# A change to a kernel

A Trainium2 kernel in raw Bass. Each change is traced through the code before it is run; then its result is given, and at the end why.

## The inputs

From the reference program:

~~~python
kernel_name = 'mk_cond_resid_d1_seqx_r2_324d77'
_drawn_inputs = setup_inputs
def setup_inputs(seed: int=0):
    np.random.seed(seed)
    _w = jnp.asarray
    def _rec_inputs():
        import jax
        import jax.numpy as jnp
        _rk = jax.random.key(seed)
        x = 7.22e-05 + 1 * jax.random.normal(jax.random.fold_in(_rk, 1), (16, 512, 1024), jnp.float32)
        _lenS = 512 - jax.random.randint(jax.random.fold_in(_rk, 7), (16,), 0, max(1, 512 // 4) + 1, jnp.int32)
        _lenS2 = 512 - jax.random.randint(jax.random.fold_in(_rk, 8), (16,), 0, max(1, 512 // 4) + 1, jnp.int32)
        cond_2048 = jax.random.bernoulli(jax.random.fold_in(_rk, 11), 0.5063, (16, 1024)).astype(jnp.float32)
        return (x, cond_2048)
    x, cond_2048 = _rec_inputs()
    def _L0_cond_setup():
        import jax, jax.numpy as jnp
        import numpy as np
        NH = 8
        NEG = -1e+30
        key = jax.random.key(seed)
        k1, k2, k3, k4 = jax.random.split(key, 4)
        B, D, T = (4, 512, 1024)
        x = jax.random.normal(k1, (B, D, T), dtype=jnp.float32)
        mask = jax.random.randint(k2, (B, T), 0, 2).astype(jnp.float32)
        lim = float(np.sqrt(6.0 / (D + D)))
        Wq = jax.random.uniform(k3, (D, D), dtype=jnp.float32, minval=-lim, maxval=lim)
        Wo = jax.random.uniform(k4, (D, D), dtype=jnp.float32, minval=-lim, maxval=lim)
        return {'x': x, 'mask': mask, 'Wq': Wq, 'Wo': Wo}
    _L0_cond_all = _L0_cond_setup()
    _L0_cond_in = {k: v for k, v in _L0_cond_all.items() if k in ('Wq', 'Wo')}
    del _L0_cond_all
    return {'x': x, 'cond_2048': cond_2048, 'L0_cond_Wq': _L0_cond_in['Wq'], 'L0_cond_Wo': _L0_cond_in['Wo']}
def setup_inputs(seed=0):
    import zlib
    import numpy as np
    out = dict(_drawn_inputs(seed))
    spreads = {}
    factors = {}
    for name, (base, spread) in spreads.items():
        noise = np.random.default_rng([zlib.crc32(name.encode()), seed]).standard_normal(out[name].shape)
        drawn = base * np.exp(spread * noise) if base else spread * noise
        out[name] = jnp.asarray(drawn.astype(out[name].dtype))
    for name, factor in factors.items():
        out[name] = (out[name] * factor).astype(out[name].dtype)
    return out
~~~

## The kernel

This version passes the check below. Parts that the changes do not touch are left out, as marked.

~~~python
from contextlib import ExitStack
import concourse.bass as bass
from concourse import mybir
P = 128
F32 = mybir.dt.float32
F32R = mybir.dt.float32r
BF16 = mybir.dt.bfloat16
F16 = mybir.dt.float16
I32 = mybir.dt.int32
ALU = mybir.AluOpType
ACT = mybir.ActivationFunctionType
AX = mybir.AxisListType
HEADS = 8
DK = 64
PAIRS = HEADS // 2
NEG = -1e30
SLOTS = 4
OPA, OPB, OPY, OPX = range(4)
PAIR_STEPS = [
    ((0, 0), (0, 1), "proj", (2, 1)), ((0, 3), (0, 4), "proj", (3, 0)), ((1, 0), (1, 1), "proj", (3, 1)),
    ((1, 3), (1, 4), "out", 0), ((2, 0), (2, 1), "out", 1), ((2, 3), (2, 4), "out", 2), ((3, 0), (3, 1), "out", 3),
    ((3, 3), (3, 4), "out", 4),
    ((4, 3), (4, 3), "proj", (4, 0)), ((4, 4), (4, 4), "proj", (4, 1)), ((5, 3), (5, 4), "proj", (5, 0)),
    ((6, 0), (6, 1), "proj", (5, 1)), ((7, 0), (7, 1), "proj", (6, 0)), ((7, 3), (7, 4), "w", 0)]
V_STEPS = {1: ((0, 2, 1), (0, 3, 0)), 2: ((4, 0, 0), (4, 0, 1)), 3: ((5, 0, 0), (5, 1, 0)), 4: ((6, 3, 0), (6, 4, 0))}
XT_STEPS = [(1, 2, 1), (2, 2, 1), (3, 2, 1), (4, 1, 0), (4, 2, 1)]
XBAR_STEP = (6, 2, 1)
MT_AT = 1
CTX_HIGH_AT = {(0, 4): 3, (4, 1): 0, (4, 4): 1, (6, 4): 2}
CTX_LOW_AT = {(1, 1, 0): 3, (4, 4, 0): 0, (5, 1, 0): 1, (7, 1, 0): 2}
RECIPROCAL_AT = [(2, 1), (2, 1), (2, 1), (2, 1)]
SCALE_AT = [(3, 0), (3, 1)]
MASKED_AT = [(0, 0), (0, 1)]
WO_HIGH_AT = [(0, 3), (0, 4), (1, 0), (1, 1)]
WO_LOW_AT = [(1, 3), (1, 4), (2, 0), (2, 1)]
ADD_W_AT = [(0, 0), (0, 1), (0, 3), (0, 4), (1, 0)]
SCATTER_TAIL_AT = [(1, 1), (1, 3), (1, 4), (2, 0), (2, 1)]
GATHER_TAIL_AT = [(2, 3), (2, 4), (3, 0), (3, 1), (3, 3)]
SCATTER_AT = [(3, 4), (4, 0), (4, 1), (5, 0), (5, 1)]
TAIL_SUM_AT = [(4, 3), (4, 4), (5, 2), (5, 3), (5, 4)]
GATHER_AT = [(6, 0), (6, 1), (6, 3), (6, 4), (7, 0)]
SUM_AT = [(7, 1), (7, 2), (7, 3), (7, 4)]
FIRST_SUM_AT = [(0, 0), (0, 1), (0, 3), (0, 4)]
HOT_ROW_AT = [(0, 0), (0, 3), (1, 0), (1, 2), (1, 3), (1, 4), (2, 0), (2, 2), (2, 3), (2, 4), (3, 0), (3, 2), (3, 3), (3, 4)]
ORDER_AT = [(0, 1), (0, 4), (1, 1), (1, 3), (1, 4), (2, 0), (2, 1), (2, 3), (2, 4), (3, 0), (3, 1), (3, 3), (3, 4), (4, 0)]
FULL_PROJ_AT = [(0, 3), (1, 3), (2, 3), (4, 2), (4, 3), (5, 3), (6, 3), (7, 3)]
FULL_PROJ = [(2, 1), (3, 0), (3, 1), (4, 0), (4, 1), (5, 0), (5, 1), (6, 0)]
FULL_OUT_AT = [(0, 5), (0, 5), (0, 6), (0, 6), (0, 7), (0, 7), (1, 1), (1, 3)]
class Form:
    def __init__(self, name, NT, R, T, NP, NA, split):
        self.name, self.NT, self.R, self.T = name, NT, R, T
        self.C = NT * R
        self.H = self.C // 2
        self.NTALL = -(-T // R)
        self.RL = T - R * (self.NTALL - 1)
        self.NTAIL = self.NTALL - NT
        self.NB = 3 if split else 2
        self.NP, self.NA = NP, NA
        self.split = split
        self.values_at = {2: [(1, k) for k in range(NT)]} if split else \
            {k: [(0, k - 1) if k else (1, NT - 1)] for k in range(NT)}
    def rows(self, k):
        return self.RL if k == self.NTALL - 1 else self.R
def misc_jobs(form, has_prev, has_next):
    NT = form.NT
    table = {(h, k): [] for h in range(HEADS) for k in range(NT)}
    def whole(part, name, arg, at):
        table[at].append((part, name, arg, None))
    def in_chunks(name, arg, first, last):
        if first == last:
            table[first] += [(0, name, arg, (0, 1)), (1, name, arg, (2, 3))]
        else:
            table[first] += [(0, name, arg, (0,)), (1, name, arg, (1,))]
            table[last] += [(0, name, arg, (2,)), (1, name, arg, (3,))]
    if form.split:
# ... lines 76 to 78 left out
        for pair, places in V_STEPS.items():
            if pair < PAIRS or has_next:
                for i, (h, k, part) in enumerate(places):
                    whole(part, "V", (pair, i), (h, k))
        for first, last, name, arg in PAIR_STEPS:
            if (has_prev if name == "out" else name == "w" or arg[0] < PAIRS or has_next):
                in_chunks(name, arg, first, last)
        if has_next:
# ... lines 87 to 98 left out
    for h in range(HEADS):
        if h % 2 == 1 and (h < 7 or has_next):
            whole(0, "V", ((h + 1) // 2, 0), (h, 0))
            whole(0, "V", ((h + 1) // 2, 1), (h, 1))
# ... lines 103 to 120 left out
def pool_jobs(form, has_prev, has_next, has_third):
    NT, NTAIL = form.NT, form.NTAIL
# ... lines 123 to 156 left out
def masked_at(form):
    return MASKED_AT if form.split else [(2, 4)]
# ... lines 159 to 171 left out
def front_jobs(form):
    return ([("xT", k, -1) for k in range(form.NT)] + [("proj", (0, 0), 0), ("proj", (0, 1), 0)]
            + [("V", (0, 0), 0), ("V", (0, 1), 0), ("proj", (1, 0), 0)]
            + ([("order", 1, 0)] if form.split else []) + [("proj", (1, 1), 0)]
            + [("proj", (2, 0), 0), ("mT", 0, 0)])
def tail_jobs(form):
    return [("L", -1, 0)] + [("out", k, 0) for k in range(form.NT)]
def with_banks(form):
    def bankless(name):
        return form.split and name == "mT"
    def give(job, back, at, two_back):
        name, arg = job
        if bankless(name):
            return None, None, at, two_back
        return at % 2, two_back[-2], at + 1, [two_back[-1], (name, arg, back)]
    def give_list(jobs, at, two_back):
        out = []
        for name, arg, back in jobs:
            bank, before, at, two_back = give((name, arg), back, at, two_back)
            out.append((name, arg, bank, before))
        return out, at, two_back
    def give_table(table, at, two_back):
        out, banks = {}, {}
        for step, jobs in table.items():
            out[step] = []
            for part, name, arg, chunks in jobs:
                before = None
                if chunks is None or chunks[0] == 0:
                    banks[name, arg], before, at, two_back = give((name, arg), 0, at, two_back)
                ends = chunks is None or chunks[-1] == 3
                out[step].append((part, name, arg, chunks, banks[name, arg], before, ends))
        return out, at, two_back
    def one_later(two_back):
        return [(name, arg, back - 1) for name, arg, back in two_back]
# ... lines 206 to 211 left out
    last, at, end = give_table(tables[2], at, one_later(end))
    tail, _, _ = give_list(tail_jobs(form), at, one_later(end))
    return front, first, mid, last, tail
def at_least(eng, sem, value):
    if not isinstance(value, int) or value > 0:
        eng.wait_ge(sem, value)
def wait_alone(eng, sem, value, passed):
    if not isinstance(value, int) or value > 0:
        eng.wait_ge(sem, value)
        eng.sem_inc(passed, 1)
def attention_kernel(nc, x_rows, mask_t, wq, wqT, woT, out_rows, B, T, D):
    KD = D // P
    TT = T // P
    forms = [Form("small", 5, 108, T, 8, 2, True), Form("middle", 5, 116, T, 7, 2, True),
             Form("full", 8, 128, T, 2, 1, False)]
    SCALE = float(DK) ** -0.5
    with ExitStack() as ctx:
        def sb(name, shape, dt, stack=ctx):
            return stack.enter_context(nc.sbuf_tensor(name, shape, dt))
        def psum(name, shape, dt):
            return ctx.enter_context(nc.psum_tensor(name, shape, dt))
        def sem(name):
            return ctx.enter_context(nc.semaphore(name))
        ST = [psum(f"scores{i}", [P, 512], F32) for i in range(3)]
        MX = [psum(f"max_scores{i}", [P, 512], F32) for i in range(2)]
        CT = psum("ctx_psum", [P, 512], F32)
        MB = [psum(f"misc{i}", [P, 512], F32) for i in range(2)]
        G = sb("G", [P, KD, D], F32)
        identR = sb("identR", [P, P], F32R)
        ones64 = sb("ones64", [P, DK], F32)
        tiny = sb("tiny", [P, 1], F32)
# ... lines 243 to 246 left out
        pos = sb("pos", [P, TT, B], F32)
        tokid = sb("tokid", [P, TT, B], F32)
        sems = {n: sem(n) for n in (
            "wqT_loaded loaded mask_loaded consts_made iotas_made consts_cast mask_cast counted pos_step pos_done g_made g_kept "
            "place_step onehots_made perm_made idx_made jidx_made ops_cleared").split()}
        wqT_loaded, loaded, mask_loaded, consts_made, iotas_made, consts_cast, mask_cast, counted, pos_step, pos_done, g_made, \
            g_kept, place_step, onehots_made, perm_made, idx_made, jidx_made, ops_cleared = sems.values()
        s_ready, mx_ready, pv_done = sem("s_ready"), sem("mx_ready"), sem("pv_done")
        xT_ready, xbar_ready, w_ready = sem("xT_ready"), sem("xbar_ready"), sem("w_ready")
        proj_ready, v_ready, mT_ready = sem("proj_ready"), sem("v_ready"), sem("mT_ready")
        l_ready, out_ready = sem("l_ready"), sem("out_ready")
        exp_done, xT_kept, hi_done, v_kept = sem("exp_done"), sem("xT_kept"), sem("hi_done"), sem("v_kept")
        xbar_kept, w_kept, ct_kept = sem("xbar_kept"), sem("w_kept"), sem("ct_kept")
        whi_done, ctx_hi_done = sem("whi_done"), sem("ctx_hi_done")
        mx_red, mcol_done, mrow_done, lo_done = sem("mx_red"), sem("mcol_done"), sem("mrow_done"), sem("lo_done")
        ctx_done, xv_done, xsum_step, masks_made = sem("ctx_done"), sem("xv_done"), sem("xsum_step"), sem("masks_made")
        out_step, out_done, rsum_done = sem("out_step"), sem("out_done"), sem("rsum_done")
        recip_step, xlo_done, ctx_lo_done = sem("recip_step"), sem("xlo_done"), sem("ctx_lo_done")
        wlo_done = sem("wlo_done")
        pacc_step, tail_added = sem("pacc_step"), sem("tail_added")
        sp_passed, pool_passed = sem("sp_passed"), sem("pool_passed")
        put_max_ops = [sem(f"put_max_ops{i}") for i in range(SLOTS)]
        put_score_ops = [sem(f"put_score_ops{i}") for i in range(SLOTS)]
        mrow_put = [sem(f"mrow_put{i}") for i in range(2)]
        gathered = [[sem(f"gathered_{p}_{i}") for i in range(max(f.NTALL for f in forms))] for p in ("even", "odd")]
        scattered = [sem(f"scattered{i}") for i in range(max(f.NTALL for f in forms))]
        start = ExitStack()
        ident = sb("ident", [P, P], F32, start)
# ... lines 275 to 284 left out
        for f, t in zip(forms, tensors):
            own = ExitStack()
            def keep(name, shape, dt, stack=own, t=t, f=f):
                t[name] = sb(f"{f.name}_{name}", shape, dt, stack)
# ... lines 289 to 297 left out
            def place_tables(stage, t=t, f=f):
                batches = 1 if f.split else B
                tables = ExitStack()
                for where, name, shape, dt in (
                        ("early", "hot_tile_f", [P, TT, B, f.NTALL], F32), ("early", "jh", [P, TT, B], F32),
                        ("early", "jl", [P, TT, B], F32), ("early", "tileno", [P, f.NTALL], F32),
                        ("early", "tileno_i", [P, f.NTALL], I32), ("early", "rowno", [P, f.R], F32),
                        ("early", "rowno_i", [P, f.R], I32), ("early", "jidx_i", [P, f.NTALL], I32),
                        ("early", "boff_i", [P, B, f.NTALL], I32), ("early", "boff", [P, B, f.NTALL], F32),
                        ("early", "hot_tile", [P, TT, batches, f.NTALL], F16), ("early", "hot_row", [P, TT, batches, f.R], F16),
                        ("late", "late_jl", [P, TT, B], F32), ("late", "late_rowno", [P, f.R], F32),
                        ("late", "late_boff", [P, B, f.NTALL], F32), ("late", "late_hot_tile", [P, TT, B, f.NTALL], F16),
                        ("late", "late_hot_row", [P, 2, TT, f.R], F16)):
                    if where == stage:
                        t[name] = sb(f"{f.name}_{name}", shape, dt, tables)
                tables.close()
            if f.split:
                late_tables.append(place_tables)
            else:
                place_tables("early")
            keep("ops", [P, SLOTS, 4, f.C], F32R)
            keep("H", [P, 2, f.C], F32R)
            keep("L", [P, 2, f.C], F32R)
            keep("V", [P, 2, f.NT, P], F32)
            if f.split:
                place_tables("early")
            keep("Pt", [P, f.NP, 2, f.H], F32)
            keep("Pacc", [P, f.NA, 2, f.H], F32)
            if not f.split:
                keep("ctxraw", [P, f.H], F32)
            keep("rsum", [P, f.H], F32)
            keep("w", [P, D], F32)
            keep("xbarT", [P, KD], F32)
            if f.split:
                keep("woT_hi", [P, KD, D], F32R)
            keep("xsum", [P, D], F32)
            keep("xv", [P, f.NA, D], F32)
            keep("mxp", [P, 2, f.NT, 2], F32)
            keep("mcol", [P, 2, f.NT], F32)
            keep("mrow", [f.NT, 2, f.R], F32R)
            if f.split:
                keep("wqT_hi", [P, KD, D], F32R)
                keep("wqT_lo", [P, KD, D], F32R)
                keep("xcT_lo", [P, KD, f.C], F32R)
                keep("woT_lo", [P, KD, D], F32R)
                keep("ctx", [P, 2, f.C], F32)
                keep("ctxT", [P, KD, f.C], F32R)
                keep("ctxT_lo", [P, KD, f.C], F32R)
            else:
                over = ExitStack()
                sb("under_wq", [P, KD, f.C - D], F32, over)
                wq_sb = sb("wq_sb", [P, KD, D], F32, over)
                over.close()
                keep("ctxT", [P, KD, f.C], F32)
                for place_late in late_tables:
                    place_late("late")
                wqT_sb = sb("wqT_sb", [P, KD, D], F32, own)
                woT_sb = sb("woT_sb", [P, KD, D], F32, own)
            own.close()
        def tokens(f, t, b, k):
            return t["xg"][:f.R, b % f.NB, k, :] if k < f.NT else t["xtail"][:f.rows(k), k - f.NT, :]
        block = ctx.enter_context(nc.Block())
        plans = [with_banks(f) for f in forms]
        def run_batches(eng, form, plan, batch, tail):
            front, first, mid, last, tail_plan = plan
            batch(0, 0, first, False, True)
            for b in range(1, B - 1):
                batch(b, b % 2, mid, True, True)
            batch(B - 1, 1, last, True, False)
            tail(tail_plan)
        def fitting_form(eng, body):
            eng.wait_ge(pos_done, 2)
            n = eng.value_load(n_max_i[0:1, 0:1], min_val=0, max_val=T)
            with eng.If(n <= forms[0].C):
                body(forms[0], tensors[0], plans[0])
            with eng.Else():
                with eng.If(n <= forms[1].C):
                    body(forms[1], tensors[1], plans[1])
                with eng.Else():
                    body(forms[2], tensors[2], plans[2])
        @block.sync
        def _(sp):
# ... lines 380 to 382 left out
            def body(f, t, plan):
                NT, R = f.NT, f.R
                def copy_operands(s, h):
                    slot, r0, stage = h % SLOTS, DK * (h % 2), (h // 2) % 2
                    hi = t["H"][r0:r0 + DK, stage, :]
                    lo = t["L"][r0:r0 + DK, stage, :]
                    wait_alone(sp, lo_done, s - h % 2 + 2, sp_passed)
                    wait_alone(sp, s_ready, 2 * NT * (s - SLOTS + 1), sp_passed)
                    for op, half, src in ((OPA, 0, hi), (OPA, 1, lo), (OPB, 0, hi), (OPB, 1, hi), (OPY, 0, hi),
                                          (OPX, 0, lo)):
                        sp.dma_start(t["ops"][DK * half:DK * half + DK, slot, op, :].bitcast(F32),
                                     src.bitcast(F32)).then_inc(
                                       put_max_ops[slot] if op in (OPA, OPB) else put_score_ops[slot], 16)
                def put_max_row(s, h):
                    wait_alone(sp, mrow_done, s + 1, sp_passed)
                    sp.dma_start(t["ops"][DK:DK + 1, h % SLOTS, OPX, :].bitcast(F32).rearrange("o (k r) -> o k r", r=R),
                                 t["mrow"][:, h % 2, :].bitcast(F32)).then_inc(mrow_put[h % 2], 16)
# ... lines 400 to 404 left out
                def batch(b, par, table, has_prev, has_next):
                    for h in range(HEADS):
                        s = HEADS * b + h
                        if h < HEADS - 3 or has_next:
                            copy_operands(s + 3, h + 3)
                        if h < HEADS - 1 or has_next:
                            put_max_row(s + 1, h + 1)
# ... lines 412 to 414 left out
        def _(pool):
# ... lines 416 to 427 left out
            def body(f, t, plan):
                NT, R, NTALL, NTAIL = f.NT, f.R, f.NTALL, f.NTAIL
# ... lines 430 to 433 left out
                def gather(b, k):
                    if k == 0 and b > 0:
                        pool.wait_ge(idx_made, b + 1 if f.split else 2)
                    at_least(pool, scattered[k], 16 * (b + 1 - (f.NB if k < NT else 1)))
                    r = f.rows(k)
                    nc.gpsimd.indirect_dma_start(
                        out=tokens(f, t, b, k), out_offset=None, in_=x_rows,
                        in_offset=bass.IndirectOffsetOnAxis(ap=t["idx"][:r, b, k:k + 1], axis=0),
                    ).then_inc(gathered[b % 2][k], 16)
                def scatter(b, k):
                    if k < NT:
                        wait_alone(pool, out_done, NT * b + k + 1, pool_passed)
                    else:
                        wait_alone(pool, tail_added, NTAIL * b + k - NT + 1, pool_passed)
                    r = f.rows(k)
                    nc.gpsimd.indirect_dma_start(
                        out=out_rows, in_=tokens(f, t, b, k), in_offset=None,
                        out_offset=bass.IndirectOffsetOnAxis(ap=t["idx"][:r, b, k:k + 1], axis=0),
                    ).then_inc(scattered[k], 16)
                def add_w(b, i):
                    if i == 0:
                        at_least(pool, w_kept, b + 1)
                        at_least(pool, xsum_step, (NTALL - 1) * (b + 1))
                    r, xk = f.rows(NT + i), tokens(f, t, b, NT + i)
                    nc.gpsimd.tensor_tensor(xk, xk, t["w"][:r, :], ALU.add).then_inc(tail_added, 1)
                def job(name, ahead, arg, b):
                    if name == "scatter":
                        scatter(b + ahead, arg)
                    elif name == "gather":
                        gather(b + ahead, arg)
                    elif name == "add_w":
                        add_w(b + ahead, arg)
                    elif name == "sum_tokens":
                        sum_tokens(b + ahead, arg)
                    elif name == "wo_low":
                        wo_low(arg)
                def wo_low(c):
                    pool.wait_ge(whi_done, 2 + c)
                    nc.gpsimd.tensor_tensor(t["woT_lo"][:, c], woT_sb[:, c], t["woT_hi"][:, c].bitcast(F32),
                                            ALU.subtract).then_inc(wlo_done, 1)
                def sum_tokens(b, k):
                    acc, r = t["xsum"], f.rows(k)
                    pool.wait_ge(gathered[b % 2][k], 16 * (b // 2 + 1))
                    if k == 1:
                        at_least(pool, xbar_ready, b)
                        pool.wait_ge(gathered[b % 2][0], 16 * (b // 2 + 1))
                        other = tokens(f, t, b, 0)
                    else:
                        pool.wait_ge(xsum_step, (NTALL - 1) * b + k - 1)
                        other = acc[:r]
                    nc.gpsimd.tensor_tensor(acc[:r], other, tokens(f, t, b, k), ALU.add).then_inc(xsum_step, 1)
                def add_tile(s, h, k):
                    acc, p0 = t["Pacc"][:R, h % f.NA], (NT * s + k) % f.NP
                    if k == 1:
                        at_least(pool, l_ready, s - f.NA + 1)
                        other = t["Pt"][:R, (NT * s) % f.NP]
                    else:
                        pool.wait_ge(pacc_step, (NT - 1) * s + k - 1)
                        other = acc
                    pool.wait_ge(exp_done, 2 * (NT * s + k) + 2)
                    nc.gpsimd.tensor_tensor(acc, other, t["Pt"][:R, p0], ALU.add).then_inc(pacc_step, 1)
# ... lines 495 to 503 left out
                def batch(b, par, table, has_prev, has_next):
                    jobs = pool_jobs(f, has_prev, has_next, b + 2 < B)
                    for h in range(HEADS):
                        for k in range(NT):
                            if k > 0:
                                add_tile(HEADS * b + h, h, k)
                            for name, ahead, arg in jobs[h, k]:
                                job(name, ahead, arg, b)
                def tail(jobs):
                    for i in range(NTAIL):
                        add_w(B - 1, i)
                        scatter(B - 1, NT + i)
                    for i in range(NT):
                        scatter(B - 1, i)
                    for i in range(NTALL):
                        pool.wait_ge(scattered[i], 16 * B)
# ... lines 520 to 522 left out
        def _(act):
            act.wait_ge(consts_made, 8)
            def body(f, t, plan):
                NT, R, C, H = f.NT, f.R, f.C, f.H
                def keep_G(k, bank):
                    act.wait_ge(g_made, k + 1)
                    nc.scalar.copy(G[:, k, :], bank[:, 0:D]).then_inc(g_kept, 1)
                def wo_high(c):
                    if c == 0:
                        act.wait_ge(loaded, 32)
                        act.wait_ge(idx_made, 2)
                    nc.scalar.copy(t["woT_hi"][:, c], woT_sb[:, c]).then_inc(whi_done, 1)
                act.wait_ge(consts_cast, 1)
                if not f.split:
                    for k in range(KD):
                        keep_G(k, MB[k % 2])
                    act.wait_ge(idx_made, 2)
                zero, one = identR[DK:P, 0:1].bitcast(F32), identR[DK:DK + 1, DK:DK + 1].bitcast(F32)
                nc.scalar.copy(t["ops"][DK:P, :, OPX, :],
                               zero.unsqueeze(2).to_broadcast([DK, SLOTS, C])).then_inc(ops_cleared, 1)
                nc.scalar.copy(t["ops"][DK:P, :, OPY, :],
                               zero.unsqueeze(2).to_broadcast([DK, SLOTS, C])).then_inc(ops_cleared, 1)
                act.wait_ge(ops_cleared, 2)
                nc.scalar.copy(t["ops"][DK:DK + 1, :, OPY, :],
                               one.unsqueeze(2).to_broadcast([1, SLOTS, C])).then_inc(ops_cleared, 1)
                if f.split:
                    act.wait_ge(wqT_loaded, 16)
                    nc.scalar.copy(t["wqT_hi"][:], wqT_sb[:]).then_inc(whi_done, 1)
                def job(name, arg, bank, b, par):
                    if name == "xT":
                        act.wait_ge(xT_ready, NT * (b + 1) + arg + 1)
                        at_least(act, proj_ready, 2 * PAIRS * (b + 1))
                        nc.scalar.copy(t["xcT"][:, :, R * arg:R * arg + R],
                                       MB[bank][:, 0:KD * R].rearrange("p (c r) -> p c r", c=KD)).then_inc(xT_kept, 1)
                        if arg + f.NA < NT:
                            zero_masked(b + 1, arg + f.NA)
                    elif name == "xbar":
                        act.wait_ge(xbar_ready, b + 1)
                        at_least(act, w_ready, b)
                        nc.scalar.copy(t["xbarT"][:], MB[bank][:, 0:KD]).then_inc(xbar_kept, 1)
                    elif name == "w":
                        act.wait_ge(w_ready, b + 1)
                        at_least(act, out_done, NT * b)
                        at_least(act, tail_added, f.NTAIL * b)
                        nc.scalar.copy(t["w"][:], MB[bank][:, 0:D]).then_inc(w_kept, 1)
                    elif name == "proj":
                        g, half = arg
                        p = PAIRS * b + g
                        act.wait_ge(proj_ready, 2 * p + half + 1)
                        at_least(act, lo_done, 2 * p - 2)
                        for slot in ((2 * g) % SLOTS, (2 * g + 1) % SLOTS):
                            at_least(act, put_max_ops[slot], 64 * (2 * b + g // 2))
                            at_least(act, put_score_ops[slot], 32 * (2 * b + g // 2))
                        at_least(act, v_ready, 2 * p - 2)
                        cols = slice(half * H, half * H + H)
                        nc.scalar.copy(t["H"][:, g % 2, cols], MB[bank][:, 0:H]).then_inc(hi_done, 1)
                    elif name == "V":
                        g, part = arg
                        p = PAIRS * b + g
                        n = min(4, NT - 4 * part)
                        act.wait_ge(v_ready, 2 * p + part + 1)
                        at_least(act, pv_done, NT * (2 * p - 2))
                        nc.scalar.copy(t["V"][:R, g % 2, 4 * part:4 * part + n, :],
                                       MB[bank][:R, 0:n * P].rearrange("r (k c) -> r k c", k=n)).then_inc(v_kept, 1)
                def keep_sums(s, bank):
                    act.wait_ge(l_ready, s + 1)
                    at_least(act, ctx_done, s)
                    nc.scalar.activation(t["rsum"][:], MB[bank][:, 0:H], ACT.Identity,
                                         bias=tiny[:, 0:1]).then_inc(rsum_done, 1)
                def max_row(h, b, s, bank):
                    act.wait_ge(mT_ready, s + 1)
                    at_least(act, mrow_put[h % 2], 16 * ((HEADS // 2) * b + h // 2))
                    row = CT[:NT, H:H + R] if f.split else MB[bank][:NT, 0:R]
                    nc.scalar.copy(t["mrow"][:, h % 2, :], row).then_inc(mrow_done, 1)
                def keep_ctx(s, h):
                    act.wait_ge(pv_done, NT * (s + 1))
                    at_least(act, ctx_done, s)
                    nc.scalar.copy(t["ctxraw"][:], CT[:, 0:H]).then_inc(ct_kept, 1)
                def ctx_high(b, pair):
                    act.wait_ge(ctx_done, HEADS * b + 2 * pair + 2)
                    if b == 0 and pair == 0:
                        act.wait_ge(wlo_done, 1 + KD)
                        act.wait_ge(idx_made, B)
                    at_least(act, out_ready, NT * b)
                    nc.scalar.copy(t["ctxT"][:, pair, :], t["ctx"][:, pair % 2, :]).then_inc(ctx_hi_done, 1)
                def zero_masked(b, k):
                    act.wait_ge(gathered[b % 2][k], 16 * (b // 2 + 1))
                    if b == 0 and k == 0:
                        act.wait_ge(masks_made, 3)
                    at_least(act, xT_ready, NT * b + k + 1 - f.NA)
                    nc.scalar.mul(t["xv"][:R, (NT * b + k) % f.NA, :], tokens(f, t, b, k),
                                  t["valid"][:R, b, k:k + 1]).then_inc(xv_done, 1)
# ... lines 615 to 666 left out
                def tail(jobs):
                    if not f.split:
                        keep_ctx(HEADS * B - 1, HEADS - 1)
                    keep_sums(HEADS * B - 1, jobs[0][2])
                    if f.split:
                        ctx_high(B - 1, PAIRS - 1)
# ... lines 673 to 675 left out
        def _(dve):
# ... lines 677 to 680 left out
            dve.wait_ge(consts_made, 8)
            nc.vector.tensor_copy(identR[:], ident[:]).then_inc(consts_cast, 1)
            dve.wait_ge(counted, 1)
            nc.vector.tensor_copy(cnt[:].rearrange("p t b -> p (t b)"), ST[0][:, 0:TT * B]).then_inc(pos_step, 1)
# ... lines 685 to 699 left out
            def body(f, t, plan):
                NT, R, C, H, NTALL = f.NT, f.R, f.C, f.H, f.NTALL
# ... lines 702 to 719 left out
                def hot_tiles(hot_tile):
                    hot_f = t["hot_tile_f"][:].rearrange("p t b i -> p (t b) i")
                    nc.vector.tensor_tensor(hot_f, t["tileno"][:].unsqueeze(1).to_broadcast(hot_shape), flat(t["jh"]),
                                            ALU.is_equal).then_inc(place_step, 1)
                    dve.wait_ge(place_step, NTALL + 4 + 4 * f.split)
                    nc.vector.tensor_tensor(hot_tile[:].rearrange("p t b i -> p (t b) i"), hot_f, flat(tokid),
                                            ALU.mult).then_inc(onehots_made, 1)
                def first_hot_tiles():
                    shape = [P, TT, NTALL]
                    nc.vector.tensor_tensor(t["hot_tile_f"][:, :, 0], t["tileno"][:].unsqueeze(1).to_broadcast(shape),
                                            t["jh"][:, :, 0].unsqueeze(2).to_broadcast(shape), ALU.is_equal).then_inc(place_step, 1)
                    dve.wait_ge(place_step, NTALL + 4)
                    nc.vector.tensor_tensor(t["hot_tile"][:, :, 0], t["hot_tile_f"][:, :, 0],
                                            tokid[:, :, 0].unsqueeze(2).to_broadcast(shape), ALU.mult).then_inc(onehots_made, 1)
                def hot_rows(tt):
                    nc.vector.tensor_tensor(t["hot_row"][:, tt, 1:], t["rowno"][:].unsqueeze(1).to_broadcast([P, B - 1, R]),
                                            t["jl"][:, tt, 1:].unsqueeze(2).to_broadcast([P, B - 1, R]),
                                            ALU.is_equal).then_inc(onehots_made, 1)
                def move_tables():
                    dve.wait_ge(wlo_done, 1)
                    for name in ("jl", "rowno", "boff"):
                        nc.vector.tensor_copy(t["late_" + name][:], t[name][:]).then_inc(place_step, 1)
                def hot_row_of(b):
                    if b == 1:
                        dve.wait_ge(place_step, NTALL + 8)
                    at_least(dve, perm_made, b - 1)
                    nc.vector.tensor_tensor(t["late_hot_row"][:, b % 2], t["late_rowno"][:].unsqueeze(1).to_broadcast([P, TT, R]),
                                            t["late_jl"][:, :, b].unsqueeze(2).to_broadcast([P, TT, R]),
                                            ALU.is_equal).then_inc(onehots_made, 1)
                def idx_of(b, bank):
                    dve.wait_ge(perm_made, b + 1)
                    nc.vector.tensor_tensor(t["idx"][:R, b], MB[bank][:R, 0:NTALL], t["late_boff"][:R, b],
                                            ALU.add).then_inc(idx_made, 1)
# ... lines 753 to 766 left out
                def reduce_max(s, h, m):
                    dve.wait_ge(mx_ready, 2 * NT * s + m + 1)
                    nc.vector.tensor_reduce(t["mxp"][:R, h % 2, m // 2, m % 2:m % 2 + 1], MX[m % 2][:R, 0:H], AX.X,
                                            ALU.max).then_inc(mx_red, 1)
                    if m == 2 * NT - 1:
                        dve.wait_ge(mx_red, 2 * NT * (s + 1))
                        at_least(dve, mT_ready, s - 1)
                        nc.vector.tensor_reduce(t["mcol"][:R, h % 2, :], t["mxp"][:R, h % 2], AX.X, ALU.max,
                                                negate=True).then_inc(mcol_done, 1)
                def job(name, arg, bank, b, par, s):
                    if name == "proj":
# ... lines 778 to 781 left out
                        nc.vector.tensor_tensor(t["L"][:, g % 2, cols], MB[bank][:, 0:H],
                                                t["H"][:, g % 2, cols].bitcast(F32), ALU.subtract).then_inc(lo_done, 1)
                    elif name == "order":
                        idx_of(arg, bank)
                    elif name == "out":
                        finish_tile(b - 1, arg, bank)
                    elif name == "xT" and f.split:
                        dve.wait_ge(xT_kept, NT * (b + 1) + arg + 1)
                        cols = slice(R * arg, R * arg + R)
                        nc.vector.tensor_tensor(t["xcT_lo"][:, :, cols],
                                                MB[bank][:, 0:KD * R].rearrange("p (c r) -> p c r", c=KD),
                                                t["xcT"][:, :, cols].bitcast(F32), ALU.subtract).then_inc(xlo_done, 1)
                def reciprocal(s, quarter):
                    dve.wait_ge(rsum_done, s + 1)
                    cols = slice(H * quarter // 4, H * (quarter + 1) // 4)
                    nc.vector.reciprocal(t["rsum"][:, cols], t["rsum"][:, cols]).then_inc(recip_step, 1)
                def ctx_low(b, pair):
                    dve.wait_ge(ctx_hi_done, PAIRS * b + pair + 1)
                    nc.vector.tensor_tensor(t["ctxT_lo"][:, pair, :], t["ctx"][:, pair % 2, :],
                                            t["ctxT"][:, pair, :].bitcast(F32), ALU.subtract).then_inc(ctx_lo_done, 1)
# ... lines 802 to 820 left out
                def alone(name, arg, b, par, h):
                    if name == "reciprocal":
                        reciprocal(HEADS * b + h, arg)
                    elif name == "scale":
                        if h < 0:
                            scale(HEADS * b + h, HEADS + h, b - 1, 1 - par, arg)
                        else:
                            scale(HEADS * b + h, h, b, par, arg)
                    elif name == "ctx_low":
                        ctx_low(b - 1 if arg == PAIRS - 1 else b, arg)
                def finish_tile(b, k, bank):
                    xk = tokens(f, t, b, k)
                    dve.wait_ge(out_ready, NT * b + k + 1)
                    dve.wait_ge(w_kept, b + 1)
                    nc.vector.scalar_tensor_tensor(out=xk, in0=MB[bank][:R, 0:D],
                                                   scalar=t["valid"][:R, b, k:k + 1], in1=xk, op0=ALU.mult,
                                                   op1=ALU.add).then_inc(out_step, 1)
                    dve.wait_ge(out_step, NT * b + k + 1)
                    nc.vector.scalar_tensor_tensor(out=xk, in0=t["w"][:R, :], scalar=t["inv"][:R, b, k:k + 1],
                                                   in1=xk, op0=ALU.mult, op1=ALU.add).then_inc(out_done, 1)
# ... lines 841 to 886 left out
                def tail(jobs):
                    for name, arg, bank, before in jobs:
                        job(name, arg, bank, B, B % 2, HEADS * B - 1)
                        if name == "L":
                            for quarter in range(4):
                                alone("reciprocal", quarter, B, B % 2, -1)
                            for half in range(2):
                                alone("scale", half, B, B % 2, -1)
                            if f.split:
                                alone("ctx_low", PAIRS - 1, B, B % 2, -1)
# ... lines 897 to 899 left out
        def _(pe):
# ... lines 901 to 909 left out
            def body(f, t, plan):
                NT, R, C, H, NTALL = f.NT, f.R, f.C, f.H, f.NTALL
                def order(b, bank, col):
                    for tt in range(TT):
                        last = nc.tensor.matmul(bank[:R, col], t["hot_row"][:, tt, b, :], t["hot_tile"][:, tt, b, :],
                                                start=(tt == 0), stop=(tt == TT - 1))
                    last.then_inc(perm_made, 1)
                def late_order(b, bank):
                    pe.wait_ge(onehots_made, 3 + b)
                    for tt in range(TT):
                        last = nc.tensor.matmul(bank[:R, 0:NTALL], t["late_hot_row"][:, b % 2, tt, :],
                                                t["late_hot_tile"][:, tt, b, :], start=(tt == 0), stop=(tt == TT - 1))
                    last.then_inc(perm_made, 1)
# ... lines 923 to 925 left out
                def make_G(k, bank, rows):
                    for m in rows:
                        last = nc.tensor.matmul(bank[:, 0:D], wq_sb[:, m, P * k:P * k + P], woT_sb[:, m, :],
                                                start=(m == 0), stop=(m == KD - 1))
                    if m == KD - 1:
                        last.then_inc(g_made, 1)
# ... lines 932 to 943 left out
                def tile_cols(i):
                    return slice(R * i, R * i + R)
                def half_cols(i):
                    return slice(H * i, H * i + H)
                def pair_cols(i):
                    return slice(P * i, P * i + P)
                def max_scores(s, s4, h, m):
                    ops = t["ops"][:, h % SLOTS]
                    if m == 0:
                        pe.wait_ge(put_max_ops[h % SLOTS], 64 * (s4 + 1))
                    at_least(pe, mx_red, 2 * NT * s + m - 1)
                    nc.tensor.matmul(MX[m % 2][:R, 0:H], ops[:, OPA, tile_cols(m // 2)], ops[:, OPB, half_cols(m % 2)],
                                     start=True, stop=True).then_inc(mx_ready, 1)
                def scores(s, s2, h, k):
# ... lines 958 to 962 left out
                    for half in range(2):
# ... lines 964 to 966 left out
                        at_least(pe, exp_done, 2 * NT * (s - h) + last_user + 1)
                        nc.tensor.matmul(banks[half][:R, 0:H], ops[:, OPA, tile_cols(k)], ops[:, OPB, half_cols(half)],
                                         start=True, stop=False)
                    for half in range(2):
                        nc.tensor.matmul(banks[half][:R, 0:H], ops[:, OPY, tile_cols(k)], ops[:, OPX, half_cols(half)],
                                         start=False, stop=True).then_inc(s_ready, 1)
                def times_values(s, p, h, k):
# ... lines 974 to 978 left out
                    for half in range(2):
                        pe.wait_ge(exp_done, 2 * (NT * s + k) + half + 1)
                        last = nc.tensor.matmul(CT[DK * half:DK * half + DK, 0:H],
                                                t["V"][:R, (h // 2) % 2, k, DK * (h % 2):DK * (h % 2) + DK],
                                                t["Pt"][:R, (NT * s + k) % f.NP, half, :],
                                                start=(k == 0), stop=(k == NT - 1))
                    last.then_inc(pv_done, 1)
                def bank_left(name, arg, b):
                    if name == "xT":
                        at_least(pe, xlo_done if f.split else xT_kept, NT * (b + 1) + arg + 1)
                    elif name == "xbar":
                        at_least(pe, xbar_kept, b + 1)
                    elif name == "w":
                        at_least(pe, w_kept, b + 1)
                    elif name == "order":
                        at_least(pe, idx_made, arg + 1)
                    elif name == "proj":
                        at_least(pe, lo_done, 2 * (PAIRS * b + arg[0]) + arg[1] + 1)
                    elif name == "V":
                        at_least(pe, v_kept, 2 * (PAIRS * b + arg[0]) + arg[1] + 1)
                    elif name == "mT":
                        at_least(pe, mrow_done, HEADS * b + arg + 1)
                    elif name == "L":
                        at_least(pe, rsum_done, HEADS * b + arg + 1)
                    elif name == "out":
                        at_least(pe, out_step, NT * (b - 1) + arg + 1)
                def product(out, left, left_whole, left_at, right, right_whole, right_at, c):
                    if not f.split:
                        return nc.tensor.matmul(out, left_whole[left_at], right_whole[right_at],
                                                start=(c == 0), stop=(c == KD - 1))
                    lefts = [t[n] for n in ((left + "_hi", left + "_lo") if left == "wqT" else (left, left + "_lo"))]
                    rights = [t[n] for n in ((right + "_hi", right + "_lo") if right == "woT" else (right, right + "_lo"))]
                    for i, (a, z) in enumerate(((0, 0), (0, 1), (1, 0))):
                        last = nc.tensor.matmul(out, lefts[a][left_at], rights[z][right_at],
                                                start=(c == 0 and i == 0), stop=(c == KD - 1 and i == 2))
                    return last
                def job(name, arg, bank, before, b, par, s, chunks=range(KD)):
                    mb = None if bank is None else MB[bank]
                    if before and chunks[0] == 0:
                        bank_left(before[0], before[1], b + before[2])
                    if name == "xT":
                        pe.wait_ge(xv_done, NT * (b + 1) + arg + 1)
                        for c in range(KD):
                            last = nc.tensor.transpose(mb[:, R * c:R * c + R], t["xv"][:R, (NT * (b + 1) + arg) % f.NA, P * c:P * c + P],
                                                       identR[:R, :R].bitcast(F32))
                        last.then_inc(xT_ready, 1)
                    elif name == "order":
                        late_order(arg, mb)
                    elif name == "xbar":
                        pe.wait_ge(xsum_step, (NTALL - 1) * (b + 1))
                        for c in range(KD):
                            last = nc.tensor.matmul(mb[:, c:c + 1], t["xsum"][:R, P * c:P * c + P], mean_col[:R, :],
                                                    start=True, stop=True)
                        last.then_inc(xbar_ready, 1)
                    elif name == "w":
                        if chunks[0] == 0:
                            pe.wait_ge(xbar_kept, b + 1)
                        for c in chunks:
                            last = nc.tensor.matmul(mb[:, 0:D], t["xbarT"][:, c:c + 1].to_broadcast([P, P]), G[:, c, :],
                                                    start=(c == 0), stop=(c == KD - 1))
                        if c == KD - 1:
                            last.then_inc(w_ready, 1)
                    elif name == "proj":
                        g, half = arg
                        if chunks[0] == 0:
                            pe.wait_ge(xlo_done if f.split else xT_kept, NT * (b + g // PAIRS + 1))
                        for c in chunks:
                            last = product(mb[:, 0:H], "wqT", wqT_sb, (slice(None), c, pair_cols(g % PAIRS)),
                                           "xcT", t["xcT"], (slice(None), c, half_cols(half)), c)
                        if c == KD - 1:
                            last.then_inc(proj_ready, 1)
                    elif name == "V":
                        g, part = arg
                        pe.wait_ge(lo_done, 2 * (PAIRS * b + g) + 2)
                        for i in range(min(4, NT - 4 * part)):
                            cols = tile_cols(4 * part + i)
                            nc.tensor.matmul(mb[:R, P * i:P * i + P], t["H"][:, g % 2, cols], identR[:],
                                             start=True, stop=False)
                            last = nc.tensor.matmul(mb[:R, P * i:P * i + P], t["L"][:, g % 2, cols], identR[:],
                                                    start=False, stop=True)
                        last.then_inc(v_ready, 1)
                    elif name == "mT":
                        pe.wait_ge(mcol_done, s + 1)
                        if f.split:
                            at_least(pe, ctx_done, s - 2)
                            at_least(pe, mrow_done, s)
                        row = CT[:NT, H:H + R] if f.split else mb[:NT, 0:R]
                        nc.tensor.transpose(row, t["mcol"][:R, arg % 2, :], identR[:R, :R].bitcast(F32)).then_inc(mT_ready, 1)
                    elif name == "L":
                        pe.wait_ge(pacc_step, (NT - 1) * (s + 1))
                        for half in range(2):
                            last = nc.tensor.matmul(mb[DK * half:DK * half + DK, 0:H], ones64[:R, :],
                                                    t["Pacc"][:R, arg % HEADS % f.NA, half, :], start=True, stop=True)
                        last.then_inc(l_ready, 1)
                    elif name == "out":
                        if chunks[0] == 0:
                            pe.wait_ge(ctx_lo_done if f.split else ctx_done, (PAIRS if f.split else HEADS) * b)
                            if f.split and b == 1 and arg == 0:
                                pe.wait_ge(wlo_done, 1 + KD)
                        for c in chunks:
                            last = product(mb[:R, 0:D], "ctxT", t["ctxT"],
                                           (slice(None), c, tile_cols(arg)),
                                           "woT", woT_sb, (slice(None), c, slice(None)), c)
                        if c == KD - 1:
                            last.then_inc(out_ready, 1)
                for (name, arg, bank, before), (_, _, b) in zip(plan[0], front_jobs(f)):
                    if before:
                        bank_left(*before)
                    if f.split and (name, arg) == ("proj", (0, 0)):
                        pe.wait_ge(wlo_done, 1)
                    if name == "mT":
# ... lines 1090 to 1093 left out
                    job(name, arg, bank, None, b, b % 2, 0)
                    if f.split and name == "xT" and arg < KD:
                        make_G(1, MX[1], (arg,))
                for m in range(2 * NT):
# ... lines 1098 to 1104 left out
                def misc(jobs, b, par, s, part):
                    for at, name, arg, chunks, bank, before, ends in jobs:
                        if at == part and not (name == "L" and f.split):
                            job(name, arg, bank, before, b, par, s + 1 if name == "mT" else s - 1, chunks or range(KD))
# ... lines 1109 to 1128 left out
                def tail(jobs):
                    for tiles in f.values_at.values():
                        for back, tile in tiles:
                            if back:
                                times_values(HEADS * B - 1, PAIRS * B - 1, HEADS - 1, tile)
                    for name, arg, bank, before in jobs:
                        job(name, arg, bank, before, B, B % 2, HEADS * B - 1)
                run_batches(pe, f, plan, batch, tail)
            fitting_form(pe, body)
def kernel(x, cond_2048, L0_cond_Wq, L0_cond_Wo):
# ... lines 1139 to 1142 left out
    B, D, T = x.shape
# ... lines 1144 to 1153 left out
    ins = [nc.dram_tensor(n, a.shape, F32, kind="ExternalInput").ap() for n, a in arrays.items()]
    out = nc.dram_tensor("out_rows", (B * T, D), F32, kind="ExternalOutput").ap()
# ... lines 1156 to 1159 left out
~~~

## The check

Each version is built for the chip and then run in the instruction-level simulator with its race detector on. The run must end, and the outputs must be finite and agree with the reference within bounds. A version can fail by a data race, a semaphore race, a deadlock, NaN or inf, wrong values, a read of memory that it has not written, or a refusal by the build. The simulator fills memory that was never written with NaN and refuses most reads of bytes that still belong to an earlier tile. The race detector takes semaphore waits and drains, with what follows from them, as order. Queue order serves between TensorE's matmuls and transposes, except in the row-tile case below; on another engine it does not order a compute instruction's write after an earlier compute instruction's read, whatever the distance. It also counts as data races, when nothing orders them, two engines on one PSUM bank and 32-partition quadrant, reads included; two matmuls from different row tiles of one tiling mode into one bank and quadrant; and two Pool instructions in which different Q7 cores both read or both write the same 16 partitions, the cores being counted from each operand's start partition. A wait on an engine's compute instruction covers its earlier compute instructions. Most reads of SBUF or PSUM bytes last written under another tensor's name are refused, padding included.

## Change 1, to the kernel above

~~~diff
--- before.py
+++ after.py
@@ -57,6 +57,7 @@
         self.NB = 3 if split else 2
         self.NP, self.NA = NP, NA
         self.split = split
+        self.keeps_q = split and self.C <= 540
         self.values_at = {2: [(1, k) for k in range(NT)]} if split else \
             {k: [(0, k - 1) if k else (1, NT - 1)] for k in range(NT)}
     def rows(self, k):
@@ -256,6 +257,7 @@
         proj_ready, v_ready, mT_ready = sem("proj_ready"), sem("v_ready"), sem("mT_ready")
         l_ready, out_ready = sem("l_ready"), sem("out_ready")
         exp_done, xT_kept, hi_done, v_kept = sem("exp_done"), sem("xT_kept"), sem("hi_done"), sem("v_kept")
+        q_kept = sem("q_kept")
         xbar_kept, w_kept, ct_kept = sem("xbar_kept"), sem("w_kept"), sem("ct_kept")
         whi_done, ctx_hi_done = sem("whi_done"), sem("ctx_hi_done")
         mx_red, mcol_done, mrow_done, lo_done = sem("mx_red"), sem("mcol_done"), sem("mrow_done"), sem("lo_done")
@@ -317,6 +319,8 @@
                 place_tables("early")
             keep("ops", [P, SLOTS, 4, f.C], F32R)
             keep("H", [P, 2, f.C], F32R)
+            if f.keeps_q:
+                keep("q", [P, 2, f.C], F32)
             keep("L", [P, 2, f.C], F32R)
             keep("V", [P, 2, f.NT, P], F32)
             if f.split:
@@ -576,6 +580,8 @@
                         at_least(act, v_ready, 2 * p - 2)
                         cols = slice(half * H, half * H + H)
                         nc.scalar.copy(t["H"][:, g % 2, cols], MB[bank][:, 0:H]).then_inc(hi_done, 1)
+                        if f.keeps_q:
+                            nc.scalar.copy(t["q"][:, g % 2, cols], MB[bank][:, 0:H]).then_inc(q_kept, 1)
                     elif name == "V":
                         g, part = arg
                         p = PAIRS * b + g
@@ -994,6 +1000,8 @@
                         at_least(pe, idx_made, arg + 1)
                     elif name == "proj":
                         at_least(pe, lo_done, 2 * (PAIRS * b + arg[0]) + arg[1] + 1)
+                        if f.keeps_q:
+                            at_least(pe, q_kept, 2 * (PAIRS * b + arg[0]) + arg[1] + 1)
                     elif name == "V":
                         at_least(pe, v_kept, 2 * (PAIRS * b + arg[0]) + arg[1] + 1)
                     elif name == "mT":
@@ -1049,9 +1057,13 @@
                             last.then_inc(proj_ready, 1)
                     elif name == "V":
                         g, part = arg
-                        pe.wait_ge(lo_done, 2 * (PAIRS * b + g) + 2)
+                        pe.wait_ge(q_kept if f.keeps_q else lo_done, 2 * (PAIRS * b + g) + 2)
                         for i in range(min(4, NT - 4 * part)):
                             cols = tile_cols(4 * part + i)
+                            if f.keeps_q:
+                                last = nc.tensor.transpose(mb[:R, P * i:P * i + P], t["q"][:, g % 2, cols],
+                                                           identR[:].bitcast(F32))
+                                continue
                             nc.tensor.matmul(mb[:R, P * i:P * i + P], t["H"][:, g % 2, cols], identR[:],
                                              start=True, stop=False)
                             last = nc.tensor.matmul(mb[:R, P * i:P * i + P], t["L"][:, g % 2, cols], identR[:],
~~~

### Trace

1. The hunks, in order.
 - `Form` gets `keeps_q`. Small has C = 5·108 = 540, so True; middle has C = 580, so False; full is not split, so False.
 - New semaphore `q_kept`.
 - New SBUF tensor `q`, `[P, 2, 540]` F32, 4320 bytes per partition, between `H` and `L`, small only.
 - Scalar "proj" job: a second copy out of `MB[bank][:, 0:H]` into `q`, incrementing `q_kept`.
 - `bank_left` for "proj": TensorE also waits on `q_kept`.
 - TensorE "V" job: waits on `q_kept` instead of `lo_done`, and one transpose of `q` replaces two identity matmuls on `H` and `L`.

2. Which form runs? `fitting_form` takes the small body if `n <= 540`. A row of the mask has mean near 1024·0.5063 = 518 and deviation near 16, so the maximum over 16 rows can fall on either side of 540. The drawn numbers cannot be computed here. The rest follows the small body; in the middle and full bodies every new branch is off.

3. Space and placement. Later small tensors move up 4320 bytes. Lines 243 to 246 and 289 to 297 are left out, so the total cannot be formed exactly. Relative to middle, small is smaller in `ops` by 2560, in `H`, `L`, `Pacc` and `ctx` by 320 each, in `xcT_lo`, `ctxT` and `ctxT_lo` by 640 each, in `mrow` by 64 and in `rsum` by 80. It is larger in `Pt` by 17280 - 16240 = 1040. The hidden `xcT` and `xtail` also differ. No build refusal can be established. The shift also moves `ctx` and `ctxT` relative to the full form's late tables at `place_late`. If the hidden tensors are only `xg`, `xtail`, `xcT` and three index-sized tables, the end of `ctx` would pass the start of `late_jl` by several hundred bytes. That depends on unseen lines, so it stays a secondary risk.

4. Operands of the new instructions. The copy goes from fp32 PSUM to fp32 SBUF on ScalarE, which is legal. The transpose takes `t["q"][:, g % 2, cols]`, 128 partitions by 108 columns, with a 128×128 fp32 identity, into `mb[:R, P*i:P*i+P]`, 108 partitions by 128 columns. For NT = 5, part 0 covers 4·128 = 512 fp32 = one bank, and part 1 covers tile 4 in 128 columns. The shapes agree. Dropping the accumulation pair leaves no group open.

5. Is `q` written before it is read? Pair p = 0 has halves 0 and 1, so `q_kept` reaches 1, then 2. "V" with g = 0 waits for 2·0 + 2 = 2. A middle case, b = 1, g = 2, has p = 6 and waits for 14, which is the count after pair 6's second half. For g = 4, `2 * (PAIRS * b + g) + 2` names the next batch's pair 0 consistently. Columns 0:270 and 270:540 cover every tile. The reads are fed.

6. Is a slot of `q` overwritten too early? The copy for pair p follows `at_least(act, v_ready, 2 * p - 2)` in the same job. At p = 2 that is `v_ready` 2, so both V parts of pair 0, the last readers of slot 0, have completed. This closes the write after read for `q`.

7. Does the V job lose cover by dropping `lo_done`? It no longer reads `H` or `L`. Reuse of its misc bank is guarded separately through `bank_left`, which for a "proj" predecessor still waits on `lo_done` and now also on `q_kept`. TensorE therefore does not overwrite a projection bank before either reader is finished.

8. What are the neighbours of the new copy on the bank itself? ScalarE issues:
 `copy(t["H"]..., MB[bank][:, 0:H]).then_inc(hi_done, 1)`
 `copy(t["q"]..., MB[bank][:, 0:H]).then_inc(q_kept, 1)`
 VectorE, for the same job, issues
 `tensor_tensor(t["L"]..., MB[bank][:, 0:H], t["H"]..., ALU.subtract).then_inc(lo_done, 1)`.
 All three read the same misc bank on all 128 partitions, hence all four quadrants. The Trainium skill's PSUM page says two engines may not access one bank and quadrant together, reads against reads included, and that the hardware raises a collision rather than arbitrating.

9. Does a wait separate `q`'s copy from VectorE's subtract? The subtract needs `H`, so it comes after the first copy. Lines 778 to 781, which open that DVE job, are left out, but the diff changes nothing there and `q_kept` is a new semaphore. Its only waits are the two on TensorE, in `bank_left` and in "V". VectorE never waits on `q_kept`. Could it be ordered through TensorE? The TensorE instructions gated by `q_kept` come after `bank_left`, or belong to "V"; the subtract for half 0 of pair 0 depends on neither. That V needs `q_kept` 2 and follows both projections.

10. The opposite direction: does ScalarE wait for the subtract before copying to `q`? Its waits in the job precede the `H` copy: `proj_ready` 2p+half+1, `lo_done` 2p-2, the `put_*` counts and `v_ready` 2p-2. At p = 0, half = 0 the `lo_done` wait is absent, and even later it names pair p-2. Nothing stands between the two copies. When `hi_done` rises to 1, the second copy and the subtract are both free to run on `MB[bank]`.

11. First trip in numbers: front jobs begin with five "xT", then "proj" (0, 0), so that projection takes bank 5 % 2 = 1. ScalarE reads `MB[1]` into `H`, `hi_done` becomes 1, and then ScalarE reads `MB[1]` into `q` while VectorE reads `MB[1]` into `L`. A middle trip, p = 6, has the same pattern, and so does the last pair, p = 63. In the passing code the only ScalarE read ended before `hi_done`, and the subtract came after it.

12. Semaphore counting: `q_kept` is incremented on one engine only. No deadlock cycle appears, since the new copy adds no wait.

13. Weighing. The bank conflict occurs at the first projection of the small form and no wait on any schedule removes it. The possible `ctx` overlap would be met later, in batch 0. The change escapes only if the drawn masks send the run to the middle or full form. The forecast is a data race: ScalarE and VectorE both reading one misc PSUM bank, unordered.

Verdict before the run: it fails with a data race (chance of passing: 14 in 100).

### Result

The version failed with a data race.

~~~text
PsumBankConflict: PSUM bank conflict (core 0): DVE READ(misc1) and the earlier Activation READ(misc1) both use PSUM bank 7, partitions 0-31, and nothing orders them: the earlier instruction is Activation instruction #18 and engine DVE is only synchronized with Activation instructions through #17.
Prior Instruction I-16229 : ACT TensorCopy out=[dt.float32@small_q_set:[[1080, 128], [1, 270]]] in=[dt.float32@misc1_set:[[512, 128], [1, 270]]]  update:S[q_kept]++1
Current Instruction I-39478 : DVE TensorTensor wait:S[hi_done]>=1 out=[dt.float32r@small_L_set:[[1080, 128], [1, 270]]] in=[dt.float32@misc1_set:[[512, 128], [1, 270]], dt.float32@small_H_set:[[1080, 128], [1, 270]]] op=AluOpType.subtract  update:S[lo_done]++1
~~~

## Why change 1 failed

Another version passed the same check. Against the failing version:

~~~diff
--- before.py
+++ after.py
@@ -348,6 +348,7 @@
                 keep("ctxT", [P, KD, f.C], F32R)
                 keep("ctxT_lo", [P, KD, f.C], F32R)
             else:
+                keep("ctx_side", [P, 32], F32)
                 over = ExitStack()
                 sb("under_wq", [P, KD, f.C - D], F32, over)
                 wq_sb = sb("wq_sb", [P, KD, D], F32, over)
@@ -579,9 +580,9 @@
                             at_least(act, put_score_ops[slot], 32 * (2 * b + g // 2))
                         at_least(act, v_ready, 2 * p - 2)
                         cols = slice(half * H, half * H + H)
-                        nc.scalar.copy(t["H"][:, g % 2, cols], MB[bank][:, 0:H]).then_inc(hi_done, 1)
                         if f.keeps_q:
                             nc.scalar.copy(t["q"][:, g % 2, cols], MB[bank][:, 0:H]).then_inc(q_kept, 1)
+                        nc.scalar.copy(t["H"][:, g % 2, cols], MB[bank][:, 0:H]).then_inc(hi_done, 1)
                     elif name == "V":
                         g, part = arg
                         p = PAIRS * b + g
@@ -1000,8 +1001,6 @@
                         at_least(pe, idx_made, arg + 1)
                     elif name == "proj":
                         at_least(pe, lo_done, 2 * (PAIRS * b + arg[0]) + arg[1] + 1)
-                        if f.keeps_q:
-                            at_least(pe, q_kept, 2 * (PAIRS * b + arg[0]) + arg[1] + 1)
                     elif name == "V":
                         at_least(pe, v_kept, 2 * (PAIRS * b + arg[0]) + arg[1] + 1)
                     elif name == "mT":
~~~

The message names the pair. Activation I-16229 copies `misc1` into `small_q`; DVE I-39478 subtracts from `misc1` into `small_L` after only `S[hi_done]>=1`. In the failing version the `H` copy comes first with `.then_inc(hi_done, 1)`, and the `q` copy of the same `MB[bank]` follows with `.then_inc(q_kept, 1)`. The first `H` copy raises `hi_done` to 1. That releases the subtract while the `q` copy may still be reading the bank. DVE is synchronized through Activation #17, likely the `H` copy; the `q` copy is #18. No DVE wait names `q_kept`.

The rule is in the check's terms and in the PSUM page: two engines may not use one bank and quadrant unordered, reads included. Banks count ST 0–2, MX 3–4, CT 5, misc0 6, misc1 7. The first projection is the sixth front job, so 5 % 2 gives `misc1`.

The repair puts the `q` copy before the `H` copy. A wait on an engine's compute instruction covers its earlier compute instructions, so `hi_done` now covers both reads of the bank. This is a cure, since the two reads become ordered. The TensorE wait on `q_kept` in `bank_left` can go, because `lo_done` there follows `hi_done` and so covers the `q` copy as well. The third difference, `ctx_side`, takes 128 bytes per partition in the full form and does not touch the pair in the message.

A chip would be harmed (not run): the skill page reports that overlapping ScalarE and VectorE reads of one bank and quadrant raise `PSUM_COLLISION` and mostly return wrong data. The passing kernel had one ScalarE read per projection, and `hi_done` covered it.

The trace in hindsight. Steps 8 to 11 decided it: three reads of one bank, and only the first covered by `hi_done`. The recount agrees: 5 % 2 = 1, `lo_done` 2p-2 naming pair p-2, last pair 63, `q` of 4320 bytes, `Pt` 17280 against 16240. Step 2 left the form open; the `small_` tensor names settle that the small form ran. Step 3's possible overlap of `ctx` with `late_jl`, "by several hundred bytes", rested on left-out tensors. The failing run stopped before it could show that, and the printed lines do not give the passing version's addresses. Its run raised no such fault, but `ctx_side` moves the full form's `ctxT` and the late tables placed after it, so that run does not settle step 3 for the failing layout. Step 9 relied on the left-out start of the DVE job, and the message confirms the wait there is `hi_done`.

To carry over. When a second ScalarE read of a PSUM bank is added after the copy whose semaphore releases VectorE onto that bank, check that the semaphore VectorE waits on is raised by the last ScalarE reader, because two reads conflict too.
